# A change to a kernel

A Trainium2 kernel in Tile for eight cores. Each change is traced through the code before it is run; then its result is given, and at the end why.

## The inputs

From the reference program:

~~~python
kernel_name = 'mk_xattn_ffn_d1_seqx_r4_23e59d'
~~~

The reference program's inputs, by name, type and shape, before any split over the cores:

~~~text
x: bfloat16 [8, 256, 256]
ctx_768: bfloat16 [8, 256, 192]
L0_xattn_Wq: bfloat16 [256, 256]
L0_xattn_Wk: bfloat16 [256, 192]
L0_xattn_Wv: bfloat16 [256, 192]
L0_xattn_Wo: bfloat16 [256, 256]
L0_xattn_bo: bfloat16 [256]
L0_ffn_gw: bfloat16 [256, 32]
L0_ffn_gb: bfloat16 [32]
L0_ffn_w1: bfloat16 [32, 256, 128]
L0_ffn_b1: bfloat16 [32, 128]
L0_ffn_w3: bfloat16 [32, 256, 128]
L0_ffn_b3: bfloat16 [32, 128]
L0_ffn_w2: bfloat16 [32, 128, 256]
L0_ffn_b2: bfloat16 [32, 256]
L0_ffn_sw1: bfloat16 [256, 256]
L0_ffn_sb1: bfloat16 [256]
L0_ffn_sw3: bfloat16 [256, 256]
L0_ffn_sb3: bfloat16 [256]
L0_ffn_sw2: bfloat16 [256, 256]
L0_ffn_sb2: bfloat16 [256]
~~~

## The kernel

This version passes the check below.

~~~python
from contextlib import ExitStack
import concourse.bass as bass
from concourse import mybir
from concourse.libnrt import PhysicalAddress
from concourse.masks import make_identity
from concourse.replica_groups import get_dma_mask_from_physical, logical_to_physical_core_id
F32 = mybir.dt.float32
BF = mybir.dt.bfloat16
ALU = mybir.AluOpType
ACT = mybir.ActivationFunctionType
AX = mybir.AxisListType
MEM = bass.MemoryType
ET = mybir.EngineType
def input_shard_spec():
    ax = ("core_a", "core_b", "hbm")
    return {"x": (ax, None, None), "ctx_768": (ax, None, None)}
def kernel(tc, ins, outs):
    nc = tc.nc
    out = outs[0]
    E, NH, T, D, C, I = 32, 4, 2, 256, 192, 128
    LAG = 24
    with ExitStack() as es:
        cp = es.enter_context(tc.tile_pool(name="const", bufs=1))
        wk = es.enter_context(tc.tile_pool(name="work", bufs=2))
        sp_ = es.enter_context(tc.tile_pool(name="sp", bufs=6))
        gp = es.enter_context(tc.tile_pool(name="gp", bufs=LAG + 4))
        dram = es.enter_context(tc.tile_pool(name="dram", bufs=1, space=MEM.DRAM))
        ps = es.enter_context(tc.tile_pool(name="ps", bufs=6, space=MEM.PSUM))
        yp = es.enter_context(tc.tile_pool(name="yp", bufs=1, space=MEM.PSUM))
        x_sb = cp.tile([128, T, D], BF, name="x_sb")
        ctx_sb = cp.tile([128, T, C], BF, name="ctx_sb")
        wk_sb = cp.tile([128, 2, C], BF, name="wk_sb")
        wv_sb = cp.tile([128, 2, C], BF, name="wv_sb")
        wqT = cp.tile([128, 2, D], BF, name="wqT")
        woT = cp.tile([128, 2, D], BF, name="woT")
        bo_sb = cp.tile([128, D], BF, name="bo_sb")
        gb_sb = cp.tile([128, E], BF, name="gb_sb")
        gw_sb = cp.tile([128, 2, E], BF, name="gw_sb")
        bstack = cp.tile([128, I], BF, name="bstack")
        b2_sb = cp.tile([128, D], BF, name="b2_sb")
        sw1_sb = cp.tile([128, 2, D], BF, name="sw1_sb")
        sw3_sb = cp.tile([128, 2, D], BF, name="sw3_sb")
        sw2_sb = cp.tile([128, 2, D], BF, name="sw2_sb")
        w1_sb = cp.tile([128, E, 2, I], BF, name="w1_sb")
        w3_sb = cp.tile([128, E, 2, I], BF, name="w3_sb")
        w2_sb = cp.tile([128, E, D], BF, name="w2_sb")
        ident = cp.tile([128, 128], BF, name="ident")
        warm = cp.tile([128, 512], BF, name="warm")
        every = [cp.tile([128, 8, D], BF, name=f"every{t}") for t in range(T)]
        mine = [cp.tile([128, D], BF, name=f"mine{t}") for t in range(T)]
        nc.sync.dma_start(out=x_sb[:], in_=ins["x"].rearrange("b (t p) d -> p (b t) d", p=128))
        nc.scalar.dma_start(out=ctx_sb[:], in_=ins["ctx_768"].rearrange("b (p t) d -> p (b t) d", p=128))
        nc.sync.dma_start(out=wk_sb[:], in_=ins["L0_xattn_Wk"].rearrange("(p t) d -> p t d", p=128))
        nc.sync.dma_start_transpose(out=wqT[:], in_=ins["L0_xattn_Wq"][:, :])
        nc.scalar.dma_start(out=wv_sb[:], in_=ins["L0_xattn_Wv"].rearrange("(t p) d -> p t d", p=128))
        nc.vector.memset(warm[:], 0.0)
        make_identity(nc, ident[:])
        epst = cp.tile([128, 1], F32, name="epst")
        nc.vector.memset(epst[:], 1e-5)
        v_sb = cp.tile([128, T, NH, 64], BF, name="v_sb")
        ones1 = cp.tile([128, 128], BF, name="ones1")
        nc.vector.memset(ones1[:], 1.0)
        nc.gpsimd.memset(bo_sb[:], 0.0)
        nc.gpsimd.memset(gb_sb[:], 0.0)
        nc.gpsimd.memset(bstack[:], 0.0)
        nc.gpsimd.memset(b2_sb[:], 0.0)
        xn = cp.tile([128, T, D], BF, name="xn")
        st = cp.tile([128, T, 6], F32, name="st")
        mv = cp.tile([128, T, 2], F32, name="mv")
        lg1 = cp.tile([128, T], F32, name="lg1")
        rs1 = cp.tile([128, T], F32, name="rs1")
        es.enter_context(tc.manual_schedule(engines={ET.PE, ET.Activation, ET.DVE, ET.Pool, ET.SP}))
        nc.scalar.preload_act_table_set("natural_log_exp_and_others")
        for t in range(T):
            nc.vector.bn_stats(out=st[:, t], in_=x_sb[:, t])
            nc.vector.bn_aggr(out=mv[:, t], in_=st[:, t])
            nc.scalar.activation(lg1[:, t:t + 1], mv[:, t, 1:2], ACT.Ln, bias=epst[:, 0:1], scale=1.0)
            nc.scalar.activation(rs1[:, t:t + 1], lg1[:, t:t + 1], ACT.Exp, scale=-0.5)
        cwpad = cp.tile([128, T, E], BF, name="cwpad")
        cwv = cp.tile([128, T, E], BF, name="cwv")
        nc.gpsimd.dma_start(out=bo_sb[0:1, :], in_=ins["L0_xattn_bo"][None, :])
        nc.gpsimd.dma_start(out=gw_sb[:], in_=ins["L0_ffn_gw"].rearrange("(p k) e -> p k e", k=2))
        nc.gpsimd.dma_start(out=gb_sb[0:1, :], in_=ins["L0_ffn_gb"][None, :])
        nc.gpsimd.dma_start(out=bstack[0:32, :], in_=ins["L0_ffn_b1"][:, :])
        nc.gpsimd.dma_start(out=bstack[32:64, :], in_=ins["L0_ffn_b3"][:, :])
        nc.gpsimd.dma_start(out=bstack[64:66, :], in_=ins["L0_ffn_sb1"].rearrange("(a i) -> a i", a=2))
        nc.gpsimd.dma_start(out=bstack[66:68, :], in_=ins["L0_ffn_sb3"].rearrange("(a i) -> a i", a=2))
        cwT = cp.tile([128, T, 128], BF, name="cwT")
        nc.gpsimd.memset(cwT[:], 0.0)
        nc.gpsimd.memset(cwT[32:33], 1.0)
        nc.gpsimd.dma_start(out=b2_sb[0:32, :], in_=ins["L0_ffn_b2"][:, :])
        nc.gpsimd.dma_start(out=b2_sb[32:33, :], in_=ins["L0_ffn_sb2"][None, :])
        for t in range(T):
            nc.gpsimd.memset(every[t][:], 0.0)
        nc.sync.dma_start(out=sw1_sb[:], in_=ins["L0_ffn_sw1"].rearrange("(p k) f -> p k f", k=2))
        nc.sync.dma_start(out=sw3_sb[:], in_=ins["L0_ffn_sw3"].rearrange("(p k) f -> p k f", k=2))
        nc.sync.dma_start_transpose(out=woT[:], in_=ins["L0_xattn_Wo"][:, :])
        CH = 4
        for e0 in range(0, E, CH):
            sl = slice(e0, e0 + CH)
            nc.sync.dma_start(out=w1_sb[:, sl], in_=ins["L0_ffn_w1"][sl].rearrange("e (p k) i -> p e k i", k=2))
            nc.sync.dma_start(out=w3_sb[:, sl], in_=ins["L0_ffn_w3"][sl].rearrange("e (p k) i -> p e k i", k=2))
        nc.sync.dma_start(out=sw2_sb[:], in_=ins["L0_ffn_sw2"].rearrange("(j p) f -> p j f", p=128))
        def load_w2(e0):
            sl = slice(e0, e0 + CH)
            nc.sync.dma_start(out=w2_sb[:, sl], in_=ins["L0_ffn_w2"][sl].rearrange("e i d -> i e d"))
        for e0 in range(0, 16, CH):
            load_w2(e0)
        def bank(shape, dt=F32):
            return ps.tile(shape, dt, name="bank", tag="bank")
        y = [yp.tile([128, 512], F32, name=f"y{t}") for t in range(T)]
        def fill(n, cols=256):
            for _ in range(n):
                nc.tensor.matmul(y[0][:, 0:cols], lhsT=warm[:, 0:128], rhs=warm[:, 0:cols], start=True, stop=True)
        def copy(eng, dst, src):
            if eng == "act":
                nc.scalar.copy(dst, src)
            else:
                nc.vector.tensor_copy(dst, src)
        def tr(srcs, b=None):
            n = srcs[0].shape[-1]
            if b is None:
                b = bank([128, len(srcs), 128], BF)
            for i, s in enumerate(srcs):
                nc.tensor.transpose(b[0:n, i, :], s, ident[:])
            return b[0:n]
        def mm(o, l, r, start=True, stop=True, skip=False):
            nc.tensor.matmul(o, lhsT=l, rhs=r, start=start, stop=stop, skip_group_check=skip)
        f2 = lambda ap: ap.rearrange("p t q -> p (t q)")
        ctxT = cp.tile([96, 2, T, 128], BF, name="ctxT")
        wkT = cp.tile([96, 2, 256], BF, name="wkT")
        wvT = cp.tile([96, 2, 256], BF, name="wvT")
        xnT = cp.tile([128, T, 2, 128], BF, name="xnT")
        kT = cp.tile([128, 2, 256], BF, name="kT")
        biasT = cp.tile([128, 68], F32, name="biasT")
        fl = lambda tl: tl[:].rearrange("p c t q -> p (c t) q")
        inter = lambda tl: tl[:].rearrange("q c (p t) -> q c t p", t=2)
        quad = lambda b: b.rearrange("q (c t) p -> q c t p", t=2)
        qT = cp.tile([128, T, 2, 128], BF, name="qT")
        def norm1(t):
            nc.vector.tensor_scalar(out=xn[:, t], in0=x_sb[:, t], scalar1=mv[:, t, 0:1], scalar2=rs1[:, t:t + 1],
                                    op0=ALU.subtract, op1=ALU.mult)
        def tr_x(t):
            b = tr([xn[:, t, d * 128:(d + 1) * 128] for d in range(2)])
            copy("dve", xnT[:, t], b)
        def q_mm(t):
            b = bank([128, 2, 128])
            for o in range(2):
                for c in range(2):
                    mm(b[:, o], wqT[:, c, o * 128:(o + 1) * 128], xnT[:, t, c], c == 0, c == 1)
            if t == 0:
                nc.vector.tensor_scalar(out=qT[:, t], in0=b[:], scalar1=0.125, scalar2=None, op0=ALU.mult)
            else:
                nc.scalar.activation(qT[:, t], b[:], ACT.Copy, scale=0.125)
        fill(10)
        bc = tr([ctx_sb[:, t, c * 96:(c + 1) * 96] for c in range(2) for t in range(T)])
        b = tr([wk_sb[:, o, c * 96:(c + 1) * 96] for c in range(2) for o in range(2)])
        copy("act", inter(wkT), quad(b))
        norm1(0)
        copy("dve", fl(ctxT), bc)
        norm1(1)
        bwv = tr([wv_sb[:, o, c * 96:(c + 1) * 96] for c in range(2) for o in range(2)])
        tr_x(0)
        copy("dve", wvT[:].rearrange("q c p -> q (c p)"), bwv.rearrange("q n p -> q (n p)"))
        bk = bank([128, 2, 256])
        for o in range(2):
            for c in range(2):
                mm(bk[:, o], wkT[:, c, o * 128:(o + 1) * 128], f2(ctxT[:, c]), c == 0, c == 1)
        copy("act", kT[:], bk[:])
        q_mm(0)
        tr_x(1)
        bv = y[1][:].rearrange("p (t d) -> p t d", t=2)
        for t in range(T):
            for c in range(2):
                mm(bv[:, t], ctxT[:, c, t], wvT[:, c], c == 0, c == 1)
        copy("act", v_sb[:], bv.rearrange("p t (h w) -> p t h w", h=NH))
        P_sb = cp.tile([128, T, 2, 2, 256], BF, name="P_sb")
        PT_sb = cp.tile([128, T, 2, 4, 128], BF, name="PT_sb")
        nmax = {(t, h, pr): cp.tile([128, 1], F32, name=f"nmax{t}{h}{pr}") for t in range(T) for h in range(2) for pr in range(2)}
        half = [slice(0, 64), slice(64, 128)]
        sb_, pt_, av_, dn_, bp_ = {}, {}, {}, {}, {}
        def scores(t):
            for hh in range(2):
                if t:
                    sb_[t, hh] = bank([128, 2, 256])
                for pr in range(2):
                    if not t:
                        sb_[t, hh, pr] = bank([128, 256])
                    dst = sb_[t, hh][:, pr] if t else sb_[t, hh, pr][:]
                    mm(dst, qT[half[hh], t, pr], kT[half[hh], pr])
        nmax1 = [cp.tile([128, 2], F32, name=f"nmax1{h}") for h in range(2)]
        def rowmax(t, hh, pr=None):
            if t and pr is not None:
                nc.vector.tensor_reduce(out=nmax1[hh][:, pr:pr + 1], in_=sb_[t, hh][:, pr], axis=AX.X, op=ALU.max,
                                        negate=True)
            elif t:
                nc.vector.tensor_reduce(out=nmax1[hh][:], in_=sb_[t, hh][:], axis=AX.X, op=ALU.max, negate=True)
            else:
                nc.vector.tensor_reduce(out=nmax[t, hh, pr][:], in_=sb_[t, hh, pr][:], axis=AX.X, op=ALU.max, negate=True)
        def exp_(t, hh, pr):
            if t:
                nc.scalar.activation(P_sb[:, t, hh, pr], sb_[t, hh][:, pr], ACT.Exp, bias=nmax1[hh][:, pr:pr + 1])
            else:
                nc.scalar.activation(P_sb[:, t, hh, pr], sb_[t, hh, pr][:], ACT.Exp, bias=nmax[t, hh, pr][:])
        def tr_p(t, hh):
            pt_[t, hh] = tr([P_sb[:, t, hh, pr, kt * 128:(kt + 1) * 128] for pr in range(2) for kt in range(T)])
        def cp_p(t, hh, eng="dve"):
            copy(eng, PT_sb[:, t, hh], pt_[t, hh])
        def den(t, hh):
            if hh == 0:
                dn_[t] = bank([128, 2, 128])
            for kt in range(T):
                mm(dn_[t][half[hh]], ones1[:, 0:64], PT_sb[:, t, hh].rearrange("k (p t) q -> k t p q", p=2)[:, kt],
                   kt == 0, kt == 1)
        def av(t, hh):
            if hh == 0:
                av_[t] = y[1][:, 0:256].rearrange("p (c q) -> p c q", c=2) if t == 0 else bank([128, 2, 128])
            for pr in range(2):
                for kt in range(T):
                    mm(av_[t][half[hh], pr], v_sb[:, kt, 2 * pr + hh], PT_sb[:, t, hh, 2 * pr + kt], kt == 0, kt == 1)
        oT = cp.tile([128, 2, T, 128], BF, name="oT")
        x1 = cp.tile([128, T, D], F32, name="x1")
        xc = cp.tile([128, T, D], BF, name="xc")
        xn2 = cp.tile([128, T, D], BF, name="xn2")
        xn2T = cp.tile([128, 2, T, 128], BF, name="xn2T")
        st2 = cp.tile([128, T, 6], F32, name="st2")
        mv2 = cp.tile([128, T, 2], F32, name="mv2")
        lg2 = cp.tile([128, T], F32, name="lg2")
        rs2 = cp.tile([128, T], F32, name="rs2")
        rden = cp.tile([128, T, 2, 128], F32, name="rden")
        def recip(t):
            nc.vector.reciprocal(rden[:, t], dn_[t][:])
        def norm_o(t):
            nc.vector.tensor_tensor(out=oT[:, :, t], in0=av_[t][:], in1=rden[:, t], op=ALU.mult)
        def resid(t):
            mm(bp_[t][:], ident[:], x_sb[:, t], True, False)
            mm(bp_[t][:], ones1[:], bo_sb[:], False, False)
        def proj(t):
            for c in range(2):
                mm(bp_[t][:], oT[:, c, t], woT[:, c], False, c == 1)
        def stats(t, aggr=True):
            nc.vector.bn_stats(out=st2[:, t], in_=bp_[t][:])
            nc.scalar.copy(x1[:, t], bp_[t][:])
            if aggr:
                nc.vector.bn_aggr(out=mv2[:, t], in_=st2[:, t])
        def rstd(t):
            nc.scalar.activation(lg2[:, t:t + 1], mv2[:, t, 1:2], ACT.Ln, bias=epst[:, 0:1], scale=1.0)
            nc.scalar.activation(rs2[:, t:t + 1], lg2[:, t:t + 1], ACT.Exp, scale=-0.5)
        def norm2(t):
            nc.vector.tensor_scalar(out=xn2[:, t], in0=xc[:, t], scalar1=rs2[:, t:t + 1], scalar2=None, op0=ALU.mult)
        def center(t):
            nc.vector.tensor_scalar(out=xc[:, t], in0=x1[:, t], scalar1=mv2[:, t, 0:1], scalar2=None, op0=ALU.subtract)
        def tr2(t, eng):
            b = tr([xn2[:, t].rearrange("p (d k) -> p k d", k=2)[:, k] for k in range(2)], bp_["tr2", t])
            copy(eng, xn2T[:, :, t], b)
        def gate_mm(t):
            for k in range(2):
                mm(bp_["g"][:, t], xn2T[:, k, t], gw_sb[:, k], k == 0, False)
            mm(bp_["g"][:, t], ones1[:], gb_sb[:], False, True)
        xr = [f2(xn2T[:, k]) for k in range(2)]
        n = E + 2
        gt, hb, g2s, hs = {}, {}, {}, {}
        def evacuate(i):
            hs[i] = cp.tile([128, 2, 256], F32, name=f"hs{i}")
            bc3 = 66 + i if i < 2 else 30 + i
            nc.vector.tensor_copy(hs[i][:, 0], hb[i][:, 0])
            nc.vector.tensor_scalar(out=hs[i][:, 1], in0=hb[i][:, 1], scalar1=biasT[:, bc3:bc3 + 1], scalar2=None,
                                    op0=ALU.add)
        def weights(i):
            if i < 2:
                return ([sw1_sb[:, k, i * 128:(i + 1) * 128] for k in range(2)],
                        [sw3_sb[:, k, i * 128:(i + 1) * 128] for k in range(2)])
            return [w1_sb[:, i - 2, k] for k in range(2)], [w3_sb[:, i - 2, k] for k in range(2)]
        def stage1_mm(i, t=None):
            if i not in hb:
                if i in (4, 5):
                    hb[i] = y[i - 4][:].rearrange("p (j c) -> p j c", j=2)
                else:
                    hb[i] = bank([128, 2, 256])
            cs = slice(0, 256) if t is None else slice(t * 128, (t + 1) * 128)
            for j, w in enumerate(weights(i)):
                for k in range(2):
                    mm(hb[i][:, j, cs], w[k], xr[k][:, cs], k == 0, k == 1)
        def stage1_el(i):
            bc1, bc3 = (64 + i, 66 + i) if i < 2 else (i - 2, 30 + i)
            h = hb.pop(i)
            s = sp_.tile([128, 256], BF, name="s")
            if i in hs:
                h = hs[i]
            nc.scalar.activation(s[:], h[:, 0], ACT.Silu, bias=biasT[:, bc1:bc1 + 1])
            g = gp.tile([128, 256], BF, name="g")
            if i in OFF:
                h3 = h3p.tile([128, 256], F32, name="h3")
                nc.scalar.activation(h3[:], h[:, 1], ACT.Identity, bias=biasT[:, bc3:bc3 + 1])
                nc.gpsimd.tensor_tensor(out=g[:], in0=h3[:], in1=s[:], op=ALU.mult)
            elif i in hs:
                nc.gpsimd.tensor_tensor(out=g[:], in0=h[:, 1], in1=s[:], op=ALU.mult)
            else:
                nc.vector.scalar_tensor_tensor(out=g[:], in0=h[:, 1], scalar=biasT[:, bc3:bc3 + 1], in1=s[:],
                                               op0=ALU.add, op1=ALU.mult)
            gt[i] = g
        OFF = {8, 15}
        h3p = es.enter_context(tc.tile_pool(name="h3p", bufs=4))
        g2p = es.enter_context(tc.tile_pool(name="g2p", bufs=1))
        cwb = [cp.tile([128, 8, T * 128], BF, name=f"cwb{i}") for i in range(4)]
        def gated(i):
            g = gt.pop(i)
            if i >= 2:
                g2 = g2p.tile([128, 256], BF, name=f"g2_{i}")
                eng = nc.gpsimd if i % 3 == 2 else nc.vector
                eng.tensor_tensor(out=g2[:], in0=g[:], in1=cwb[(i - 2) // 8][:, (i - 2) % 8], op=ALU.mult)
                g = g2
            g2s[i] = g
        def stage2(i, t, last):
            w2 = sw2_sb[:, i] if i < 2 else w2_sb[:, i - 2]
            mm(y[t][:, 0:256], g2s[i][:, t * 128:(t + 1) * 128], w2, False, last, True)
        scores(0)
        q_mm(1)
        for hh in range(2):
            for pr in range(2):
                rowmax(0, hh, pr)
                exp_(0, hh, pr)
            if hh == 0:
                scores(1)
        rowmax(1, 0)
        fill(2)
        tr_p(0, 0)
        cp_p(0, 0)
        exp_(1, 0, 0)
        exp_(1, 0, 1)
        rowmax(1, 1, 0)
        fill(2)
        tr_p(0, 1)
        cp_p(0, 1)
        rowmax(1, 1, 1)
        exp_(1, 1, 0)
        exp_(1, 1, 1)
        den(0, 0)
        av(0, 0)
        den(0, 1)
        recip(0)
        av(0, 1)
        norm_o(0)
        tr_p(1, 0)
        cp_p(1, 0)
        bp_[0] = bank([128, D])
        resid(0)
        tr_p(1, 1)
        proj(0)
        stats(0, False)
        cp_p(1, 1)
        bias_b = tr([bstack[:]])
        nc.scalar.copy(biasT[:, None, :], bias_b[:, :, 0:68])
        den(1, 0)
        av(1, 0)
        nc.vector.bn_aggr(out=mv2[:, 0], in_=st2[:, 0])
        den(1, 1)
        av(1, 1)
        rstd(0)
        center(0)
        recip(1)
        norm2(0)
        norm_o(1)
        bp_[1] = bank([128, D])
        resid(1)
        hb[7] = bank([128, 2, 256])
        spare = lambda e: hb[e][:, 0, 128:256].bitcast(BF).rearrange("p (k q) -> p k q", k=2)
        bp_["tr2", 0] = spare(7)
        bp_["g"] = hb[7][:, 1, 128:128 + T * E].rearrange("p (t e) -> p t e", t=T)
        tr2(0, "dve")
        proj(1)
        stats(1)
        rstd(1)
        fill(1)
        for i in range(2):
            stage1_mm(i, 0)
        gate_mm(0)
        for i in range(2, 6):
            stage1_mm(i, 0)
        center(1)
        norm2(1)
        bp_["tr2", 1] = spare(3)
        tr2(1, "dve")
        stage1_mm(6, 0)
        stage1_mm(7, 0)
        gate_mm(1)
        for i in range(7):
            stage1_mm(i, 1)
        G = T * 8
        mx = wk.tile([128, T], F32, name="mx")
        pe_ = wk.tile([128, T, E], F32, name="pe_")
        sm = wk.tile([128, T], F32, name="sm")
        rsm = wk.tile([128, T], F32, name="rsm")
        pmx = wk.tile([128, G, 2], F32, name="pmx")
        pmn = wk.tile([128, G, 2], F32, name="pmn")
        prs = wk.tile([128, G, 3], F32, name="prs")
        gs = wk.tile([128, T, 8], F32, name="gs")
        g8 = wk.tile([128, T, 8], F32, name="g8")
        keep = wk.tile([128, T, 8], F32, name="keep")
        msk = wk.tile([128, T, E], F32, name="msk")
        mskn = wk.tile([128, T, E], F32, name="mskn")
        e8 = wk.tile([128, T, 8], F32, name="e8")
        V = nc.vector
        lgs = bp_["g"]
        V.tensor_reduce(out=mx[:], in_=lgs, axis=AX.X, op=ALU.max, negate=True)
        evacuate(0)
        for t in range(T):
            nc.scalar.activation(pe_[:, t], lgs[:, t], ACT.Exp, bias=mx[:, t:t + 1])
        nc.scalar.preload_act_table_set("silu_and_others")
        s4 = pe_[:].rearrange("p t (g j two) -> p (t g) j two", j=2, two=2)
        Q = nc.gpsimd
        V.tensor_tensor(out=pmx[:], in0=s4[:, :, :, 0], in1=s4[:, :, :, 1], op=ALU.max)
        V.tensor_tensor(out=pmn[:], in0=s4[:, :, :, 0], in1=s4[:, :, :, 1], op=ALU.min)
        Q.tensor_tensor(out=prs[:, :, 2], in0=pmx[:, :, 0], in1=pmx[:, :, 1], op=ALU.add)
        Q.tensor_tensor(out=prs[:, :, 0:2], in0=pmx[:], in1=pmn[:], op=ALU.add)
        evacuate(1)
        V.tensor_reduce(out=gs[:].rearrange("p t g -> p (t g)"), in_=prs[:], axis=AX.X, op=ALU.max)
        for t in range(T):
            V.max(out=g8[:, t], in_=gs[:, t])
        stage1_mm(7, 1)
        stage1_mm(8)
        stage1_mm(9)
        stage1_el(2)
        stage1_mm(10)
        stage1_el(3)
        stage1_mm(11)
        V.tensor_tensor(out=keep[:], in0=gs[:], in1=g8[:, :, 3:4].to_broadcast([128, T, 8]), op=ALU.is_ge)
        Q.tensor_tensor(out=msk[:].rearrange("p t (g j) -> p (t g) j", j=4),
                        in0=pe_[:].rearrange("p t (g j) -> p (t g) j", j=4),
                        in1=keep[:].rearrange("p t g -> p (t g)")[:, :, None].to_broadcast([128, G, 4]),
                        op=ALU.mult)
        stage1_el(6)
        stage1_mm(12)
        stage1_el(7)
        stage1_mm(13)
        V.tensor_reduce(out=sm[:], in_=pe_[:], axis=AX.X, op=ALU.add)
        V.reciprocal(rsm[:], sm[:])
        Q.tensor_tensor(out=mskn[:], in0=msk[:], in1=rsm[:, :, None].to_broadcast([128, T, E]), op=ALU.mult)
        for t in range(T):
            V.max(out=e8[:, t], in_=msk[:, t])
        stage1_el(8)
        stage1_mm(14)
        stage1_el(9)
        stage1_mm(15)
        for t in range(T):
            V.scalar_tensor_tensor(out=cwpad[:, t], in0=msk[:, t], scalar=e8[:, t, 3:4], in1=mskn[:, t],
                                   op0=ALU.is_ge, op1=ALU.mult)
        cw_d = dram.tile([E, T * 128], BF, name="cw_d")
        V.transpose(out=cwv[:].rearrange("p t e -> p (t e)"), in_=cwpad[:].rearrange("p t e -> p (t e)"))
        for b in range(4):
            (nc.sync if b < 2 else nc.gpsimd).dma_start(out=cw_d[:].rearrange("e (t b j) -> b e t j", t=T, b=4)[b],
                              in_=cwv[32 * b:32 * b + 32])
        stage1_el(10)
        stage1_mm(16)
        stage1_el(11)
        stage1_mm(17)
        load_w2(16)
        load_w2(20)
        nc.sync.dma_start(out=cwT[0:E].rearrange("p t q -> p (t q)"), in_=cw_d[:])
        for q in range(4):
            nc.sync.dma_start(out=cwb[q][:].rearrange("p e q -> p (e q)"),
                                in_=cw_d[8 * q:8 * q + 8, :].rearrange("e q -> (e q)")[None, :].to_broadcast([128, 8 * 256]))
        load_w2(24)
        load_w2(28)
        i, ne = 12, 18
        extra = {13: 4, 14: 0, 16: 5, 18: 1}
        gd = 0
        s0 = 0
        def gate_next(k):
            nonlocal gd
            for _ in range(k):
                if gd < n:
                    gated(gd)
                    gd += 1
        for e in range(i, n):
            if ne < n:
                stage1_mm(ne)
                ne += 1
            if e == LAG - 4:
                for t in range(T):
                    mm(y[t][:, 0:256], cwT[:, t], b2_sb[:], True, False, True)
            if e >= LAG:
                gate_next(3)
            stage1_el(e)
            if e in extra:
                stage1_el(extra[e])
            while s0 < gd - 2:
                stage2(s0, 0, False)
                s0 += 1
        gate_next(n)
        y1 = 0
        while s0 < n:
            stage2(s0, 0, s0 == n - 1)
            s0 += 1
            if y1 < 6:
                stage2(y1, 1, False)
                y1 += 1
        while y1 < n:
            stage2(y1, 1, y1 == n - 1)
            y1 += 1
        cc = es.enter_context(tc.collective(replica_groups=[list(range(8))],
                                            shared_outs=[e[:] for e in every], sems=2))
        outv = out.rearrange("r (t p) d -> t p r d", p=128)
        for t in range(T):
            nc.vector.tensor_tensor(out=mine[t][:], in0=y[t][:, 0:256], in1=x1[:, t], op=ALU.add)
            nc.scalar.dma_start(out=outv[t][:, 0], in_=mine[t][:])
            recv = cc.sems[t]
            for arm in tc.SwitchCoreId([ET.Pool], n=128):
                me = arm.logical % 8
                base = arm.logical - me
                root = logical_to_physical_core_id(base, arm.node_id_4)
                if me:
                    pa = PhysicalAddress.from_phys(root, node_id=arm.node_id_4)
                    cc.remote_dma(every[t][:, me], mine[t][:], remote_sem=recv, pid=pa.pnc, routing_id=pa.rid,
                                  dma_engine_mask=get_dma_mask_from_physical(arm.pa.phys, root))
                else:
                    tot = 0
                    for r in range(1, 8):
                        ph = logical_to_physical_core_id(base + r, arm.node_id_4)
                        tot += bin(get_dma_mask_from_physical(ph, root)).count("1")
                    cc.wait_entry_barrier(synchronizes=[every[t][:]])
                    cc.wait_inc(recv, tot, acquire=[every[t][:]])
            nc.sync.dma_start(out=outv[t][:, 1:8], in_=every[t][:, 1:8])
~~~

## The check

Each version is built for the chip and then run in the instruction-level simulator with its race detector on. The run must end, and the outputs must be finite and agree with the reference within bounds. A version can fail by a data race, a semaphore race, a deadlock, NaN or inf, wrong values, a read of memory that it has not written, or a refusal by the build. The simulator fills memory that was never written with NaN and refuses most reads of bytes that still belong to an earlier tile. Tile gives a tile its slot at its first write; tiles of one tag take their slots in the order in which the code first writes them, while other ready work may be reordered; a deadlock over slots is found when the kernel is built.

## Change 1, to the kernel above

~~~diff
--- before.py
+++ after.py
@@ -188,6 +188,8 @@
                         sb_[t, hh, pr] = bank([128, 256])
                     dst = sb_[t, hh][:, pr] if t else sb_[t, hh, pr][:]
                     mm(dst, qT[half[hh], t, pr], kT[half[hh], pr])
+        den4 = cp.tile([128, T, 2, 2], F32, name="den4")
+        rdb = cp.tile([128, T, 2, 2], BF, name="rdb")
         nmax1 = [cp.tile([128, 2], F32, name=f"nmax1{h}") for h in range(2)]
         def rowmax(t, hh, pr=None):
             if t and pr is not None:
@@ -199,19 +201,29 @@
                 nc.vector.tensor_reduce(out=nmax[t, hh, pr][:], in_=sb_[t, hh, pr][:], axis=AX.X, op=ALU.max, negate=True)
         def exp_(t, hh, pr):
             if t:
-                nc.scalar.activation(P_sb[:, t, hh, pr], sb_[t, hh][:, pr], ACT.Exp, bias=nmax1[hh][:, pr:pr + 1])
+                nc.scalar.activation(P_sb[:, t, hh, pr], sb_[t, hh][:, pr], ACT.Exp, bias=nmax1[hh][:, pr:pr + 1],
+                                     accum_out=den4[:, t, hh, pr:pr + 1])
             else:
-                nc.scalar.activation(P_sb[:, t, hh, pr], sb_[t, hh, pr][:], ACT.Exp, bias=nmax[t, hh, pr][:])
+                nc.scalar.activation(P_sb[:, t, hh, pr], sb_[t, hh, pr][:], ACT.Exp, bias=nmax[t, hh, pr][:],
+                                     **(dict(accum_out=den4[:, t, hh, pr:pr + 1]) if hh else {}))
         def tr_p(t, hh):
             pt_[t, hh] = tr([P_sb[:, t, hh, pr, kt * 128:(kt + 1) * 128] for pr in range(2) for kt in range(T)])
         def cp_p(t, hh, eng="dve"):
             copy(eng, PT_sb[:, t, hh], pt_[t, hh])
-        def den(t, hh):
+        def den0():
+            d0 = bank([128, 2])
+            for pr in range(2):
+                for kt in range(T):
+                    mm(d0[:, pr:pr + 1], PT_sb[:, 0, 0, 2 * pr + kt], ones1[:, 0:1], kt == 0, kt == 1)
+            return d0
+        def recip(t, hh, src=None):
+            with nc.allow_low_precision(reason="bf16 softmax denominators"):
+                nc.vector.reciprocal(rdb[:, t, hh], den4[:, t, hh] if src is None else src)
+        def bcast(t, hh):
             if hh == 0:
                 dn_[t] = bank([128, 2, 128])
-            for kt in range(T):
-                mm(dn_[t][half[hh]], ones1[:, 0:64], PT_sb[:, t, hh].rearrange("k (p t) q -> k t p q", p=2)[:, kt],
-                   kt == 0, kt == 1)
+            for pr in range(2):
+                mm(dn_[t][half[hh], pr], rdb[:, t, hh, pr:pr + 1].to_broadcast([128, 64]), ident[:])
         def av(t, hh):
             if hh == 0:
                 av_[t] = y[1][:, 0:256].rearrange("p (c q) -> p c q", c=2) if t == 0 else bank([128, 2, 128])
@@ -227,11 +239,8 @@
         mv2 = cp.tile([128, T, 2], F32, name="mv2")
         lg2 = cp.tile([128, T], F32, name="lg2")
         rs2 = cp.tile([128, T], F32, name="rs2")
-        rden = cp.tile([128, T, 2, 128], F32, name="rden")
-        def recip(t):
-            nc.vector.reciprocal(rden[:, t], dn_[t][:])
         def norm_o(t):
-            nc.vector.tensor_tensor(out=oT[:, :, t], in0=av_[t][:], in1=rden[:, t], op=ALU.mult)
+            nc.vector.tensor_tensor(out=oT[:, :, t], in0=av_[t][:], in1=dn_[t][:], op=ALU.mult)
         def resid(t):
             mm(bp_[t][:], ident[:], x_sb[:, t], True, False)
             mm(bp_[t][:], ones1[:], bo_sb[:], False, False)
@@ -326,39 +335,42 @@
         fill(2)
         tr_p(0, 0)
         cp_p(0, 0)
+        d0 = den0()
         exp_(1, 0, 0)
         exp_(1, 0, 1)
         rowmax(1, 1, 0)
-        fill(2)
+        recip(0, 1)
+        recip(0, 0, d0[:])
+        fill(1)
         tr_p(0, 1)
         cp_p(0, 1)
         rowmax(1, 1, 1)
         exp_(1, 1, 0)
         exp_(1, 1, 1)
-        den(0, 0)
         av(0, 0)
-        den(0, 1)
-        recip(0)
+        bcast(0, 0)
+        bcast(0, 1)
         av(0, 1)
         norm_o(0)
         tr_p(1, 0)
         cp_p(1, 0)
         bp_[0] = bank([128, D])
         resid(0)
+        recip(1, 0)
         tr_p(1, 1)
         proj(0)
         stats(0, False)
         cp_p(1, 1)
+        recip(1, 1)
         bias_b = tr([bstack[:]])
         nc.scalar.copy(biasT[:, None, :], bias_b[:, :, 0:68])
-        den(1, 0)
         av(1, 0)
+        bcast(1, 0)
         nc.vector.bn_aggr(out=mv2[:, 0], in_=st2[:, 0])
-        den(1, 1)
+        bcast(1, 1)
         av(1, 1)
         rstd(0)
         center(0)
-        recip(1)
         norm2(0)
         norm_o(1)
         bp_[1] = bank([128, D])
~~~

### Trace

1. Hunks in order.
 - Hunk 1 adds `den4` (F32, [128,2,2,2]) and `rdb` (BF, same shape) to the `const` pool.
 - Hunk 2 gives `exp_` an `accum_out` into `den4` (all of t=1, and hh=1 of t=0). It replaces `den` by `den0` (one more tile of tag "bank"), `recip(t, hh, src)` into `rdb`, and `bcast` into `dn_[t]`.
 - Hunk 3 removes `rden` (SBUF) and makes `norm_o` read `av_[t][:]` and `dn_[t][:]`.
 - Hunk 4 reorders calls: `d0 = den0()` after `cp_p(0, 0)`, four early `recip` calls, one `fill` shortened, `bcast` in place of `den`, and `av(1, 0)` ahead of the first write of `dn_[1]`.

2. Who writes `den4` before each read? `recip(0, 1)` reads `den4[:, 0, 1]`, two columns. They are written by `exp_(0,1,0)` and `exp_(0,1,1)`, where hh=1 selects the `dict(accum_out=...)`. `recip(1, 0)` and `recip(1, 1)` read columns written by the four t=1 calls. `den4[:, 0, 0]` has no writer, but its reader is `recip(0, 0, d0[:])`, which takes `src`. Whether an accumulator output overwrites its destination is not settled by a printed line; the Trainium skill (ScalarE activation tables) says only that fp32 results are summed along the free dim into the engine's accumulator. No unwritten `den4` column is read by `recip`.

3. Does `den0` compute the right sum? For pr=0, kt=0, `PT_sb[:, 0, 0, 0]` is [128 keys, 128 queries] as stationary operand and `ones1[:, 0:1]` is [128,1], so `d0[:, 0:1]` is a per-query sum. kt=1 accumulates index 1. For pr=1 the indices are 2 and 3 and the column is 1. The second group's start clears the bank's bits, but the first group is already closed and its data stay. The orientation [query, pr] matches `rdb[:, 0, 0]`.

4. Does `bcast` give the layout of the old `dn_`? The stationary operand is `rdb[:, t, hh, pr:pr+1]` broadcast to [128,64] and the moving operand is `ident`, so out[m, n] = rdb[n], on partitions `half[hh]`, columns `pr`. That is the reciprocal per query, repeated over 64 head rows, aligned with `av_[t][half[hh], pr]`. Both operands are BF. The reciprocal is rounded to bf16 under `allow_low_precision`, a relative error of about 2^-9, alongside P values that are already bf16. The four groups have disjoint columns or quadrants, and each is a single matmul. Values survive this step.

5. Can the six "bank" slots deadlock? Counting first writes: `bc` 1, wk 2, `bwv` 3, `tr_x(0)` 4, `bk` 5, `q_mm(0)` 6, `tr_x(1)` 7, `scores(0)` 8-11, `q_mm(1)` 12, `scores(1)` 13-14, `tr_p(0,0)` 15, `d0` 16, `tr_p(0,1)` 17, `dn_[0]` 18, `tr_p(1,0)` 19, `bp_[0]` 20, `tr_p(1,1)` 21, `bias_b` 22, `av_[1]` 23, `dn_[1]` 24, `bp_[1]` 25, `hb[7]` 26. Counted as if each tile took the slot of the one six before it (the free pool may give it another), which is enough to exclude a cycle:
 - 16 needs 10, released by `exp_(0,1,0)`.
 - 18 needs 12, released by the qT activation.
 - 19 needs 13 (`exp_(1,0,1)`) and 20 needs 14 (`exp_(1,1,1)`).
 - 22 needs `d0`, released by `recip(0, 0, d0[:])`.
 - 24 needs `dn_[0]`, released by `norm_o(0)`.
 - 26 needs `bp_[0]`, released by `stats(0, False)`.
 - Then `hb[0]` needs 21, `hb[1]` 22, `hb[2]` 23, `hb[3]` 24 (`norm_o(1)`), `hb[6]` 25.
 Each release is written earlier in the program than the first write that needs it, so the extra tile makes no cycle.

6. Does the engine order in the moved calls cross itself? On DVE, `recip(0, 0, d0[:])` waits for PE's `den0`, which waits for DVE's earlier `cp_p(0, 0)`. PE's `bcast(0, 0)` waits for that `recip`, issued before `cp_p(0, 1)`. `recip(1, 0)` waits for `exp_(1,0,*)`, already ahead on ACT. The old `den` matmuls took their waits on `PT_sb` with them; `av` still reads `PT_sb` and carries its own. Tile inserts the semaphores. No cycle or unordered pair appears.

7. Memory: `den4` and `rdb` hold 32 and 16 bytes per partition; `rden` frees 2 x 2 x 128 x 4 = 2048 bytes. The total shrinks.

8. Are the operands of the new `norm_o` legal? The line is `nc.vector.tensor_tensor(out=oT[:, :, t], in0=av_[t][:], in1=dn_[t][:], op=ALU.mult)`. For t=0, `av_[0]` is a view of `y[1]`, from pool `yp` with `space=MEM.PSUM`; for t=1 it is `bank(...)`, from `ps`, also PSUM. `dn_[t] = bank([128, 2, 128])` is PSUM as well. Before, `in1` was `rden[:, t]` from `cp`, in SBUF, filled by the removed `nc.vector.reciprocal(rden[:, t], dn_[t][:])`. That reciprocal was also the evacuation out of PSUM, and nothing replaces it.

9. The Trainium skill's PSUM page states that a VectorE instruction may take at most one tensor input from PSUM, and that the chip reads the second as zeros without an error. The exceptions are pointer scalars and the match-value pairs. `dn_[t]` is neither: it is a full [128,2,128] tensor input. Both trips, t=0 and t=1, break the rule on every schedule.

10. What would the rule's breach look like? The other VectorE lines with a PSUM input keep the second tensor in SBUF: `scalar_tensor_tensor` has `in1=s[:]`, and the `mine` add has `in1=x1[:, t]`. If the builder enforces the operand rule, the instruction is refused before any run. If it does not and the machine's behaviour is modelled, `oT` becomes zero, attention contributes nothing to `x1`, and finite wrong values follow. No printed line decides between the two.

11. Weighing: slots, order, shapes, orientation and space close. The open item is the double PSUM read in `norm_o`, certain on every path. It is an operand form the hardware rules forbid, and a build refusal would be met first; wrong values are second. A pass would require both builder and simulator to accept and multiply the two banks normally. The forecast is a refusal by the build.

Verdict before the run: the build refuses it (chance of passing: 17 in 100).

### Result

The version was refused by the build.

~~~text
AssertionError: tensor_tensor: in0 and in1 cannot both be in PSUM; an instruction reads at most one non-scalar input from PSUM (copy one to SBUF first)
~~~

## Trying a fix

Steps 8 and 9 found this fault: the message's in0 and in1 are `av_[t][:]` and `dn_[t][:]` of the `tensor_tensor` in `norm_o`. One must come from SBUF, so the broadcast reciprocals in `dn_[t]` are copied there first, for both t.

~~~diff
--- before.py
+++ after.py
@@ -240,6 +240,8 @@
         lg2 = cp.tile([128, T], F32, name="lg2")
         rs2 = cp.tile([128, T], F32, name="rs2")
+        rden = cp.tile([128, T, 2, 128], F32, name="rden")
         def norm_o(t):
-            nc.vector.tensor_tensor(out=oT[:, :, t], in0=av_[t][:], in1=dn_[t][:], op=ALU.mult)
+            nc.vector.tensor_copy(rden[:, t], dn_[t][:])
+            nc.vector.tensor_tensor(out=oT[:, :, t], in0=av_[t][:], in1=rden[:, t], op=ALU.mult)
         def resid(t):
             mm(bp_[t][:], ident[:], x_sb[:, t], True, False)
~~~

Each VectorE instruction of `norm_o` now has one PSUM input. The copy follows both `bcast` calls and releases the bank of `dn_[t]` no later than `norm_o` did, so the slot order holds. `rden` takes back 2048 bytes, which the kernel had before. The refusal may have hidden a fault in the zero-step stationary operand of `bcast`, in `accum_out`, or in the bf16 rounding; none looks likely. Chance of passing: 85 in 100.

The patched version passed the check.

The run confirms that one SBUF operand meets the build's rule and that the stationary operand of `bcast`, the `accum_out` lines and the bf16 reciprocals pass the check; the patched version was not run on a chip. It cures the fault. Given up are the 2048 bytes that the change had freed and the dropping of a full-width VectorE pass out of PSUM before the product. The copy could also stand on ScalarE, after both `bcast` calls.

## Why change 1 failed

The rule is that a VectorE instruction takes at most one tensor input from PSUM; the Trainium skill (PSUM) states it, and the build enforces it. Before the change, `nc.vector.reciprocal(rden[:, t], dn_[t][:])` protected the product: it took the reciprocal and also moved it to SBUF. The change takes the reciprocal earlier, into `rdb`, and `bcast` puts the spread-out values back into PSUM.

On a chip. The build refuses this version, so no program exists and nothing reaches a chip.

The trace in hindsight. The forecast was right. Steps 8 and 9 decided it and hold: the first saw where both operands lie and that the removed `reciprocal` was also the evacuation, the second gave the rule. The slot recount of step 5 holds: `d0` is the 16th first write of tag "bank", `dn_[0]` the 18th, `hb[7]` the 26th. The sizes 32, 16 and 2048 bytes of step 7 hold too. Step 10 left open whether the builder enforces the rule or a run gives wrong values; the message settles that it refuses. Step 2's doubt, whether an accumulator output overwrites its destination, is not settled by the refusal; the patched version keeps those `accum_out` lines and passes.

To carry over. When a change removes an elementwise step that read PSUM and wrote SBUF, check the memory space of every tensor input of the instruction that used its result: a VectorE instruction may take at most one from PSUM, with pointer scalars and the match-value pairs of step 9 not counted.
